# A change to a kernel

A Trainium2 kernel in Tile for eight cores. Each change is traced through the code before it is run; then its result is given, and at the end why.

## The reference

~~~python
import numpy as np
import jax
import jax.numpy as jnp
def _softmax(x, axis=-1):
    return jax.nn.softmax(x, axis=axis)
def _gelu(x):
    return jax.nn.gelu(x, approximate=True)
def _silu(x):
    return jax.nn.silu(x)
def _sigmoid(x):
    return jax.nn.sigmoid(x)
def _layernorm(x, axis=-1, eps=1e-05):
    m = jnp.mean(x, axis=axis, keepdims=True)
    v = jnp.var(x, axis=axis, keepdims=True)
    return (x - m) / jnp.sqrt(v + eps)
def _scatter_add(tgt, idx, src, axis=0):
    return tgt.at[idx].add(src)
def _segment_sum(src, seg, n):
    return jax.ops.segment_sum(src, seg, n)
kernel_name = 'mk_prb_d1_jaxref_r8_dca872'
def setup_float32(seed: int=0):
    np.random.seed(seed)
    _w = jnp.asarray
    def _L0_attn_setup():
        import jax, jax.numpy as jnp
        import numpy as np
        EMB = 128
        HEADS = 16
        HEAD_SIZE = EMB // HEADS
        B, T = (2, 256)
        key = jax.random.key(0)
        k1, k2, k3 = jax.random.split(key, 3)
        x = jax.random.normal(k1, (B, T, EMB), dtype=jnp.float32)
        w_qkv = jax.random.normal(k2, (EMB, 3 * EMB), dtype=jnp.float32) * EMB ** (-0.5)
        w_proj = jax.random.normal(k3, (EMB, EMB), dtype=jnp.float32) * EMB ** (-0.5)
        b_proj = jnp.zeros((EMB,), dtype=jnp.float32)
        return {'x': x, 'w_qkv': w_qkv, 'w_proj': w_proj, 'b_proj': b_proj}
    _L0_attn_in = _L0_attn_setup()
    def _L0_ffn_setup():
        import jax, jax.numpy as jnp
        import numpy as np
        HIDDEN = 128
        INTER = 512
        N_EXPERTS = 8
        TOP_K = 2
        INIT_STD = 0.02
        key = jax.random.key(0)
        ks = jax.random.split(key, 6)
        x = jax.random.normal(ks[0], (2, 128, HIDDEN), dtype=jnp.float32)
        Wg = jax.random.normal(ks[1], (N_EXPERTS, HIDDEN), dtype=jnp.float32) * INIT_STD
        W1 = jax.random.normal(ks[2], (N_EXPERTS, HIDDEN, INTER), dtype=jnp.float32) * INIT_STD
        b1 = jnp.zeros((N_EXPERTS, INTER), dtype=jnp.float32)
        W2 = jax.random.normal(ks[3], (N_EXPERTS, INTER, HIDDEN), dtype=jnp.float32) * INIT_STD
        b2 = jnp.zeros((N_EXPERTS, HIDDEN), dtype=jnp.float32)
        return {'x': x, 'Wg': Wg, 'W1': W1, 'b1': b1, 'W2': W2, 'b2': b2}
    _L0_ffn_in = _L0_ffn_setup()
    _d = {'L0_attn_x': _L0_attn_in['x'], 'L0_attn_w_qkv': _L0_attn_in['w_qkv'], 'L0_attn_w_proj': _L0_attn_in['w_proj'], 'L0_attn_b_proj': _L0_attn_in['b_proj'], 'L0_ffn_Wg': _L0_ffn_in['Wg'], 'L0_ffn_W1': _L0_ffn_in['W1'], 'L0_ffn_b1': _L0_ffn_in['b1'], 'L0_ffn_W2': _L0_ffn_in['W2'], 'L0_ffn_b2': _L0_ffn_in['b2']}
    _x0 = _d['L0_attn_x']
    _d['L0_attn_x'] = jax.random.normal(jax.random.fold_in(jax.random.key(0), 1), (4, 1024, 128), dtype=_x0.dtype)
    del _x0
    return _d
def reference_float32(L0_attn_x, L0_attn_w_qkv, L0_attn_w_proj, L0_attn_b_proj, L0_ffn_Wg, L0_ffn_W1, L0_ffn_b1, L0_ffn_W2, L0_ffn_b2):
    def _L0_attn_ref(x, w_qkv, w_proj, b_proj):
        import jax, jax.numpy as jnp
        import numpy as np
        EMB = 128
        HEADS = 16
        HEAD_SIZE = EMB // HEADS
        B, T = (2, 256)
        Bb, Tt, C = x.shape
        qkv = x @ w_qkv
        q, k, v = jnp.split(qkv, 3, axis=-1)
        q = q.reshape(Bb, Tt, HEADS, HEAD_SIZE).transpose(0, 2, 1, 3)
        k = k.reshape(Bb, Tt, HEADS, HEAD_SIZE).transpose(0, 2, 1, 3)
        v = v.reshape(Bb, Tt, HEADS, HEAD_SIZE).transpose(0, 2, 1, 3)
        scale = HEAD_SIZE ** (-0.5)
        wei = jnp.einsum('bhqd,bhkd->bhqk', q, k) * scale
        causal = jnp.tril(jnp.ones((Tt, Tt), dtype=bool))
        wei = jnp.where(causal, wei, -jnp.inf)
        wei = jax.nn.softmax(wei, axis=-1)
        out = jnp.einsum('bhqk,bhkd->bhqd', wei, v)
        out = out.transpose(0, 2, 1, 3).reshape(Bb, Tt, C)
        out = out @ w_proj + b_proj
        return out
    def _L0_ffn_ref(x, Wg, W1, b1, W2, b2):
        import jax, jax.numpy as jnp
        import numpy as np
        HIDDEN = 128
        INTER = 512
        N_EXPERTS = 8
        TOP_K = 2
        INIT_STD = 0.02
        orig_shape = x.shape
        xt = x.reshape(-1, HIDDEN)
        T = xt.shape[0]
        logits = xt @ Wg.T
        topk_logits, topk_idx = jax.lax.top_k(logits, TOP_K)
        w = jax.nn.softmax(topk_logits, axis=-1)
        rows = jnp.arange(T)[:, None]
        gates = jnp.zeros((T, N_EXPERTS), xt.dtype).at[rows, topk_idx].add(w)
        h = jnp.einsum('th,ehi->tei', xt, W1) + b1
        h = jax.nn.gelu(h, approximate=False)
        o = jnp.einsum('tei,eih->teh', h, W2) + b2
        y = jnp.einsum('te,teh->th', gates, o)
        return y.reshape(orig_shape)
    x = L0_attn_x
    xn = _layernorm(x, axis=-1)
    x = x + _L0_attn_ref(xn, L0_attn_w_qkv, L0_attn_w_proj, L0_attn_b_proj) + _L0_ffn_ref(xn, L0_ffn_Wg, L0_ffn_W1, L0_ffn_b1, L0_ffn_W2, L0_ffn_b2)
    return x
_drawn_inputs = setup_float32
def setup_float32(seed=0):
    import zlib
    import numpy as np
    out = dict(_drawn_inputs(seed))
    spreads = {'L0_attn_b_proj': (0.0, 0.1), 'L0_ffn_b1': (0.0, 0.483), 'L0_ffn_b2': (0.0, 0.1)}
    factors = {}
    for name, (base, spread) in spreads.items():
        noise = np.random.default_rng([zlib.crc32(name.encode()), seed]).standard_normal(out[name].shape)
        drawn = base * np.exp(spread * noise) if base else spread * noise
        out[name] = jnp.asarray(drawn.astype(out[name].dtype))
    for name, factor in factors.items():
        out[name] = (out[name] * factor).astype(out[name].dtype)
    return out
def setup_inputs():
    return {k: jnp.asarray(v).astype(jnp.bfloat16) for k, v in setup_float32(0).items()}
def reference(**inputs):
    out = reference_float32(**{k: v.astype(jnp.float32) for k, v in inputs.items()})
    return jax.tree.map(lambda v: v.astype(jnp.bfloat16), out)
~~~

## The kernel

This version passes the check below. Parts that the changes do not touch are left out, as marked.

~~~python
import contextlib
import concourse.bass as bass
import concourse.tile as tile
from concourse import mybir
from concourse.masks import make_identity
BF = mybir.dt.bfloat16
F32 = mybir.dt.float32
I32 = mybir.dt.int32
ACTF = mybir.ActivationFunctionType
ALU = mybir.AluOpType
ET = mybir.EngineType
AX = mybir.AxisListType
PSUM = bass.MemoryType.PSUM
SCALE = 8 ** -0.5
BOUND = 70.0
CAP = 192
def input_shard_spec():
    return {"L0_attn_x": (("core_a", "core_b"), None, None)}
def kernel(tc, ins, outs):
    nc = tc.nc
    x = ins["L0_attn_x"]
    wqkv, wproj, bproj = ins["L0_attn_w_qkv"], ins["L0_attn_w_proj"], ins["L0_attn_b_proj"]
    Wg, W1, b1, W2, b2 = (ins["L0_ffn_" + k] for k in ("Wg", "W1", "b1", "W2", "b2"))
    out = outs[0]
    with contextlib.ExitStack() as st:
        cst = st.enter_context(tc.tile_pool(name="cst", bufs=1))
        pp = st.enter_context(tc.tile_pool(name="pp", bufs=4))
        sm = st.enter_context(tc.tile_pool(name="sm", bufs=2))
        psS = st.enter_context(tc.tile_pool(name="psS", bufs=2, space=PSUM))
        psA = st.enter_context(tc.tile_pool(name="psA", bufs=1, space=PSUM))
        def misc(shape, dt, name):
            return psA.tile(shape, dt, name=name, tag="misc")
        xin = cst.tile([128, 8, 128], BF, name="xin")
# ... lines 34 to 36 left out
        wq = cst.tile([128, 384], BF, name="wq")
        nc.sync.dma_start(out=wq[:], in_=wqkv[:, :])
        nc.scalar.dma_start(out=xin[:, 4:8, :], in_=xv[1])
        wg = cst.tile([8, 128], BF, name="wg")
        nc.sync.dma_start(out=wg[:], in_=Wg[:, :])
        wp = cst.tile([128, 128], BF, name="wp")
# ... lines 43 to 45 left out
        b2p = cst.tile([9, 128], BF, name="b2p")
        nc.sync.dma_start(out=b2p[0:8, :], in_=b2[:, :])
        nc.sync.dma_start(out=b2p[8:9, :], in_=bproj[:].unsqueeze(0))
        par_sp = nc.sync.partition_id() % 2
        xo = cst.tile([128, 4, 128], BF, name="xo")
        xov = x[0].rearrange("(c p two) d -> two p c d", p=128, two=2)
        nc.sync.dma_start(out=xo[:], in_=xov[bass.ds(par_sp, 1), :, :, :].squeeze(0))
        b1s = cst.tile([8, 512], BF, name="b1s")
        nc.sync.dma_start(out=b1s[:], in_=b1[:, :])
        w1 = cst.tile([128, 8, 512], BF, name="w1")
        w2 = cst.tile([128, 8, 4, 128], BF, name="w2")
        for g in range(2):
            nc.sync.dma_start(out=w1[:, 4 * g:4 * g + 4, :], in_=W1[4 * g:4 * g + 4].rearrange("e h i -> h e i"))
            nc.sync.dma_start(out=w2[:, 4 * g:4 * g + 4], in_=W2[4 * g:4 * g + 4].rearrange("e (p k) h -> p e k h", k=4))
        b1t = cst.tile([128, 8, 4], BF, name="b1t")
        nc.sync.dma_start(out=b1t[:], in_=b1.rearrange("e (p k) -> p e k", k=4), allow_slow_non_contiguous=True)
        regs = {}
        warm = cst.tile([128, 512], BF, name="warm")
        epst = cst.tile([128, 1], F32, name="epst")
        dmy = cst.tile([128, 1], F32, name="dmy")
        iot = cst.tile([128, 258], F32, name="iot")
        nc.gpsimd.iota(iot[:], pattern=[[1, 258]], base=0, channel_multiplier=-1, allow_small_or_imprecise_dtypes=True)
        ident = cst.tile([128, 128], BF, name="ident")
        msk = cst.tile([128, 64], BF, name="msk")
        ut = cst.tile([128, 128], BF, name="ut")
        def first():
            nc.vector.memset(warm[:], 0.0)
            wps = psA.tile([128, 512], F32, name="wps", tag="acc")
            for k in range(11):
                nc.tensor.matmul(wps[:], lhsT=warm[:, 0:128], rhs=warm[:], start=True, stop=True)
            nc.vector.memset(epst[:], 1e-5)
            nc.vector.memset(dmy[:], 0.0)
            regs["v"] = nc.vector.partition_id() % 2
            regs["t"] = nc.tensor.partition_id() % 2
            nc.vector.tensor_scalar(out=ident[:], in0=iot[:, 0:128], scalar1=0.0, scalar2=None, op0=ALU.is_equal)
            nc.vector.tensor_scalar(out=msk[:], in0=iot[:, 0:130].rearrange("p (q two) -> p two q", two=2)[:, bass.ds(regs["v"], 1), 0:64].squeeze(1),
                                    scalar1=0.0, scalar2=None, op0=ALU.is_ge)
        cm = cst.tile([128, 4, 4, 4, 8], BF, name="cm")
        nc.gpsimd.memset(cm[:].bitcast(F32), 0.0)
        for j in range(4):
            nc.gpsimd.memset(cm[:, j, :, j, :], 1.0)
        vz = cst.tile([128, 8, 8, 4, 16], BF, name="vz")
        def vz_fill(g):
            nc.gpsimd.memset(vz[:, 4 * g:4 * g + 4].bitcast(F32), 0.0)
            for kb in range(4 * g, 4 * g + 4):
                nc.gpsimd.memset(vz[:, kb, :, 1:3, 8:16], 1.0)
        wv = cst.tile([128, 8, 2, 8], BF, name="wv")
# ... lines 93 to 95 left out
        ioe = cst.tile([128, 8], F32, name="ioe")
        nc.gpsimd.iota(ioe[:], pattern=[[1, 8]], base=0, channel_multiplier=0, allow_small_or_imprecise_dtypes=True)
        iop = cst.tile([128, 1], F32, name="iop")
        nc.gpsimd.iota(iop[:], pattern=[[1, 1]], base=0, channel_multiplier=1, allow_small_or_imprecise_dtypes=True)
        blk = cst.tile([128, 16], BF, name="blk")
# ... lines 101 to 104 left out
        ios = cst.tile([128, CAP, 8], BF, name="ios")
        nc.gpsimd.iota(ios[:], pattern=[[1, CAP], [0, 8]], base=0, channel_multiplier=0, allow_small_or_imprecise_dtypes=True)
        ones = cst.tile([128, 128], BF, name="ones")
        nc.gpsimd.memset(ones[:], 1.0)
        iop2 = cst.tile([128, 1], F32, name="iop2")
        nc.gpsimd.iota(iop2[0:64, :], pattern=[[1, 1]], base=128, channel_multiplier=1, allow_small_or_imprecise_dtypes=True)
        nc.gpsimd.iota(iop2[64:128, :], pattern=[[1, 1]], base=128, channel_multiplier=1, allow_small_or_imprecise_dtypes=True)
        ohe = cst.tile([8, 8, CAP], BF, name="ohe")
        nc.gpsimd.memset(ohe[:], 1.0)
        nc.gpsimd.affine_select(out=ohe[:], in_=ohe[:], pattern=[[1, 8], [0, CAP]], compare_op=ALU.is_equal, fill=0.0, base=0, channel_multiplier=-1)
        wz = cst.tile([128, 4, 128], BF, name="wz")
        def make_wz():
            nc.vector.tensor_tensor(out=wz[:], in0=cm[:].rearrange("p j a b d -> p j (a b d)"),
                                    in1=wq[:, 0:128].unsqueeze(1).broadcast_to([128, 4, 128]), op=ALU.mult)
        stt = cst.tile([128, 8, 6], F32, name="stt")
        mv = cst.tile([128, 8, 2], F32, name="mv")
        rs = cst.tile([128, 8], F32, name="rs")
        nb = cst.tile([128, 8], F32, name="nb")
        xn = cst.tile([128, 8, 128], BF, name="xn")
        xnT = cst.tile([128, 2, 512], BF, name="xnT")
        kT = cst.tile([128, 1024], BF, name="kT")
        qz = cst.tile([128, 4, 512], BF, name="qz")
        MAGIC = float(0x5f3759df - 0x400000)
        def ln_stats(*js):
            for j in js:
                nc.vector.bn_stats(out=stt[:, j, :], in_=xin[:, j, :])
            for j in js:
                nc.vector.bn_aggr(out=mv[:, j, :], in_=stt[:, j, :])
        def ln_norm_first():
            sd = sm.tile([128, 4], F32, name="sd")
# ... lines 135 to 143 left out
        w4 = cst.tile([128, 4], F32, name="w4")
        si = cst.tile([128, 4], I32, name="si")
        y0 = cst.tile([128, 4], F32, name="y0")
        ya = cst.tile([128, 4], F32, name="ya")
        t4 = cst.tile([128, 4], F32, name="t4")
        def ln_seed():
            nc.vector.tensor_scalar(out=w4[:], in0=mv[:, 4:8, 1], scalar1=1e-5, scalar2=0.5, op0=ALU.add, op1=ALU.mult)
            nc.vector.tensor_scalar(out=si[:], in0=w4[:].bitcast(I32), scalar1=1, scalar2=None, op0=ALU.logical_shift_right)
            nc.vector.tensor_scalar(out=y0[:].bitcast(I32), in0=si[:], scalar1=-1.0, scalar2=MAGIC, op0=ALU.mult, op1=ALU.add)
        def ln_newton(it):
            y, o = (y0[:], ya[:]) if it == 0 else (ya[:], rs[:, 4:8])
            nc.vector.tensor_tensor(out=t4[:], in0=y, in1=y, op=ALU.mult)
            nc.vector.tensor_tensor(out=t4[:], in0=t4[:], in1=w4[:], op=ALU.mult)
            nc.vector.scalar_tensor_tensor(out=o, in0=t4[:], scalar=1.5, in1=y, op0=ALU.subtract, op1=ALU.mult)
        def ln_norm():
            for j in range(4, 8):
                nc.vector.tensor_scalar(out=xn[:, j, :], in0=xin[:, j, :], scalar1=mv[:, j, 0:1], scalar2=rs[:, j:j + 1],
                                        op0=ALU.subtract, op1=ALU.mult)
        def xn_transpose(g):
            tp = misc([128, 512], BF, "tp")
            for j in range(4):
                nc.tensor.transpose(tp[:, 128 * j:128 * j + 128], xn[:, 4 * g + j, :], ident[:])
            return tp
        def xn_evac(g, tp):
            nc.vector.tensor_copy(out=xnT[:, g], in_=tp[:])
        def all_cols(g):
            return xnT[:, g]
        def own_cols(g, par):
            return xnT[:, g].rearrange("c (n two) -> c two n", two=2)[:, bass.ds(par, 1)].squeeze(1)
        def qk(g):
            o = 512 * g
            pk = psS.tile([128, 3, 512], F32, name="pk", tag="S")
            nc.tensor.matmul(pk[:, 0, :], lhsT=wq[:, 128:256], rhs=all_cols(g), start=True, stop=True)
            for j in range(4):
                nc.tensor.matmul(pk[:, 1 + j // 2, 256 * (j % 2):256 * (j % 2) + 256], lhsT=wz[:, j, :], rhs=own_cols(g, regs["t"]), start=True, stop=True)
            return pk
        def qk_evac(g, pk):
            o = 512 * g
            nc.vector.tensor_copy(out=kT[:, o:o + 512], in_=pk[:, 0, :])
            for u in range(2):
                nc.scalar.copy(out=qz[:, 2 * u:2 * u + 2, 256 * g:256 * g + 256], in_=pk[:, 1 + u, :].rearrange("p (j n) -> p j n", j=2))
        def qk_late(g):
            o = 512 * g
            pk = misc([128, 512], F32, "pkl")
            nc.tensor.matmul(pk[:], lhsT=wq[:, 128:256], rhs=all_cols(g), start=True, stop=True)
            nc.vector.tensor_copy(out=kT[:, o:o + 512], in_=pk[:])
            for u in range(2):
                pk = misc([128, 2, 256], F32, "pkq")
                for j in range(2):
                    nc.tensor.matmul(pk[:, j, :], lhsT=wz[:, 2 * u + j, :], rhs=own_cols(g, regs["t"]), start=True, stop=True)
                nc.vector.tensor_copy(out=qz[:, 2 * u:2 * u + 2, 256 * g:256 * g + 256], in_=pk[:])
        def vv(g):
            o = 512 * g
            pv = misc([128, 4, 128], F32, "pv")
            for k in range(4):
                nc.tensor.matmul(pv[:, k, :], lhsT=all_cols(g)[:, 128 * k:128 * k + 128], rhs=wv[:].rearrange("c a s d -> c (a s d)"), start=True, stop=True)
            nc.vector.tensor_copy(out=vz[:, 4 * g:4 * g + 4, :, 1:3, 0:8].rearrange("p k a s d -> p (k a) s d"),
                                  in_=pv[:].rearrange("p k (a s d) -> p (k a) s d", s=2, d=8))
        xq = cst.tile([128, 512], BF, name="xq")
        gt = cst.tile([128, 4, 9], F32, name="gt")
        gT = cst.tile([9, 512], BF, name="gT")
        pm = cst.tile([128, 4, 8], BF, name="pm")
        sel = cst.tile([128, 4, 8], BF, name="sel")
        gb = cst.tile([128, 4, 9], BF, name="gb")
        cnt = cst.tile([1, 1], F32, name="cnt")
        D = [cst.tile([128, CAP, 8], BF, name="D%d" % c) for c in range(4)]
        xno = cst.tile([128, 4, 128], BF, name="xno")
        xg = cst.tile([128, 8, CAP], BF, name="xg")
        gs = cst.tile([128, 12], F32, name="gs")
        pT = cst.tile([8, 512], BF, name="pT")
        pb = cst.tile([128, 8, 512], BF, name="pb")
        pr = cst.tile([128, 4, 512], BF, name="pr")
        GT = cst.tile([128, 12, 512], BF, name="GT")
        osb = cst.tile([128, 12, 128], BF, name="osb")
        pdr = nc.dram_tensor("pos_rows", [8, 512], BF)
        unsafe = cst.tile([1, 1], I32, name="unsafe")
        def gating():
            for g in range(2):
                nc.vector.tensor_copy(out=xq[:, 256 * g:256 * g + 256], in_=own_cols(g, regs["v"]))
            wgT = cst.tile([128, 8], BF, name="wgT")
            tg = misc([128, 8], BF, "tg")
            nc.tensor.transpose(tg[:], wg[:], ident[0:8, 0:8])
            nc.vector.tensor_copy(out=wgT[:], in_=tg[:])
            pg = misc([128, 4, 8], F32, "pg")
            for c in range(4):
                nc.tensor.matmul(pg[:, c, :], lhsT=xq[:, 128 * c:128 * (c + 1)], rhs=wgT[:], start=True, stop=True)
            lg = cst.tile([128, 4, 8], F32, name="lg")
            nc.vector.tensor_copy(out=lg[:], in_=pg[:])
            mx = cst.tile([128, 4, 8], F32, name="mx")
            mi = cst.tile([128, 4, 8], mybir.dt.uint32, name="mi")
            for c in range(4):
                nc.vector.max(out=mx[:, c, :], in_=lg[:, c, :])
                nc.vector.max_index(out=mi[:, c, :], in_max=mx[:, c, :], in_values=lg[:, c, :])
            mif = cst.tile([128, 4, 2], F32, name="mif")
            nc.vector.tensor_copy(out=mif[:], in_=mi[:, :, 0:2])
            dl = cst.tile([128, 4], F32, name="dl")
            nc.vector.tensor_tensor(out=dl[:], in0=mx[:, :, 1], in1=mx[:, :, 0], op=ALU.subtract)
            ed = cst.tile([128, 4], F32, name="ed")
            nc.scalar.activation(out=ed[:], in_=dl[:], func=ACTF.Exp)
            wt = cst.tile([128, 4, 2], F32, name="wt")
            e1 = cst.tile([128, 4], F32, name="e1")
            nc.vector.tensor_scalar(out=e1[:], in0=ed[:], scalar1=1.0, scalar2=None, op0=ALU.add)
            nc.vector.reciprocal(out=wt[:, :, 0], in_=e1[:])
            nc.vector.tensor_tensor(out=wt[:, :, 1], in0=wt[:, :, 0], in1=ed[:], op=ALU.mult)
            nc.gpsimd.memset(gt[:], 1.0)
            oh = cst.tile([128, 2, 4, 8], F32, name="oh")
            og = cst.tile([128, 2, 4, 8], F32, name="og")
            for k in range(2):
                nc.vector.tensor_tensor(out=oh[:, k], in0=ioe[:].unsqueeze(1).broadcast_to([128, 4, 8]),
                                        in1=mif[:, :, k].unsqueeze(2).broadcast_to([128, 4, 8]), op=ALU.is_equal)
                nc.vector.tensor_tensor(out=og[:, k], in0=oh[:, k], in1=wt[:, :, k].unsqueeze(2).broadcast_to([128, 4, 8]), op=ALU.mult)
            nc.vector.tensor_tensor(out=gt[:, :, 0:8], in0=og[:, 0], in1=og[:, 1], op=ALU.add)
            nc.vector.tensor_copy(out=gb[:], in_=gt[:])
            tgt = misc([9, 512], BF, "tgt")
            for c in range(4):
                nc.tensor.transpose(tgt[:, 128 * c:128 * (c + 1)], gb[:, c, :], ident[:])
            nc.vector.tensor_copy(out=gT[:], in_=tgt[:])
            nc.vector.tensor_scalar(out=ut[:], in0=iot[:, 0:128], scalar1=0.0, scalar2=None, op0=ALU.is_ge)
            nc.vector.tensor_tensor(out=sel[:], in0=oh[:, 0], in1=oh[:, 1], op=ALU.add)
            pc = misc([128, 5, 8], F32, "pc")
            nc.tensor.matmul(pc[:, 0:4, :], lhsT=ut[:], rhs=sel[:], start=True, stop=False, skip_group_check=True)
            for c in range(4):
                nc.tensor.matmul(pc[:, c + 1:5, :], lhsT=ones[:], rhs=sel[:, c, :].unsqueeze(1).broadcast_to([128, 4 - c, 8]),
                                 start=False, stop=(c == 3), skip_group_check=True)
            pmf = cst.tile([128, 4, 8], F32, name="pmf")
            nc.vector.tensor_tensor(out=pmf[:], in0=pc[:, 0:4, :], in1=sel[:], op=ALU.mult)
            nc.vector.tensor_reduce(out=cnt[:], in_=pc[0:1, 4, :], axis=AX.X, op=ALU.max)
            nc.vector.tensor_scalar(out=pm[:], in0=pmf[:], scalar1=-1.0, scalar2=250.0, op0=ALU.add, op1=ALU.min)
        def dispatch():
            tpm = misc([8, 512], BF, "tpm")
            for c in range(4):
                nc.tensor.transpose(tpm[:, 128 * c:128 * (c + 1)], pm[:, c, :], ident[:])
            nc.vector.tensor_copy(out=pT[:], in_=tpm[:])
            nc.sync.dma_start(out=pdr[:, :], in_=pT[:])
            nc.sync.dma_start(out=pb[:], in_=pdr[:, :].unsqueeze(0).broadcast_to([128, 8, 512]))
            prv = pdr[:, :].rearrange("(u v) n -> v u n", v=2)
            for v in range(2):
                nc.sync.dma_start(out=pr[64 * v:64 * v + 64], in_=prv[v].unsqueeze(0).broadcast_to([64, 4, 512]))
            txo = misc([128, 4, 128], BF, "txo")
            for c in range(4):
                nc.tensor.transpose(txo[:, c, :], xq[:, 128 * c:128 * c + 128], ident[:])
            nc.vector.tensor_copy(out=xno[:], in_=txo[:])
            for c in range(4):
                nc.vector.tensor_tensor(out=D[c][:], in0=ios[:], in1=pm[:, c, :].unsqueeze(1).broadcast_to([128, CAP, 8]), op=ALU.is_equal)
        def dispatch_mm():
            for b in range(3):
                px = misc([128, 64, 8], F32, "px")
                for c in range(4):
                    nc.tensor.matmul(px[:], lhsT=xno[:, c, :], rhs=D[c][:, 64 * b:64 * b + 64, :], start=(c == 0), stop=(c == 3))
                nc.vector.tensor_copy(out=xg[:, :, 64 * b:64 * b + 64].rearrange("p e s -> p s e"), in_=px[:])
        def slot_gates():
            gsp = misc([128, 12], F32, "gsp")
            for e in range(8):
                for c in range(4):
                    nc.tensor.matmul(gsp[:, e:e + 1], lhsT=D[c][:, 0:128, e], rhs=gb[:, c, e:e + 1], start=(c == 0), stop=(c == 3))
            for e in range(8):
                v, t = e % 2, 8 + e // 2
                for c in range(4):
                    nc.tensor.matmul(gsp[64 * v:64 * v + 64, t:t + 1], lhsT=D[c][:, 128:CAP, e], rhs=gb[:, c, e:e + 1], start=(c == 0), stop=(c == 3),
                                     tile_position=(0, 64 * v))
            nc.vector.tensor_copy(out=gs[:], in_=gsp[:])
        def make_GT():
            nc.vector.tensor_scalar(out=GT[:, 0:8, :], in0=pb[:], scalar1=iop[:, 0:1], scalar2=None, op0=ALU.is_equal)
            nc.vector.tensor_scalar(out=GT[:, 8:12, :], in0=pr[:], scalar1=iop2[:, 0:1], scalar2=None, op0=ALU.is_equal)
        gel = [cst.tile([128, 4, CAP], BF, name="gel%d" % e) for e in range(8)]
        def up(e):
            ph = psS.tile([128, 3, 512], F32, name="ph", tag="S")
            for k in range(4):
                o = ph[:, k // 2, CAP * (k % 2):CAP * (k % 2) + CAP]
                nc.tensor.matmul(o, lhsT=b1s[:].rearrange("e (p k) -> e k p", k=4)[:, k, :], rhs=ohe[:, e, :], start=True, stop=False)
                nc.tensor.matmul(o, lhsT=w1[:, e, :].rearrange("h (p k) -> h k p", k=4)[:, k, :], rhs=xg[:, e, :], start=False, stop=True)
            return ph
        def gelu(e, ph):
            nc.scalar.activation(out=gel[e][:].rearrange("p (a b) s -> p a (b s)", b=2), in_=ph[:, 0:2, 0:2 * CAP], func=ACTF.Gelu)
        def down(q):
            po = misc([128, 4, 128], F32, "po")
            for a in range(4):
                t = 4 * q + a
                if t < 8:
                    for k in range(4):
                        nc.tensor.matmul(po[:, a, :], lhsT=gel[t][:, k, 0:128], rhs=w2[:, t, k, :], start=(k == 0), stop=(k == 3))
                else:
                    for v in range(2):
                        e = 2 * (t - 8) + v
                        for k in range(4):
                            nc.tensor.matmul(po[64 * v:64 * v + 64, a, :], lhsT=gel[e][:, k, 128:CAP], rhs=w2[:, e, k, :], start=(k == 0), stop=(k == 3),
                                             tile_position=(0, 64 * v))
            nc.vector.tensor_tensor(out=osb[:, 4 * q:4 * q + 4, :], in0=po[:], in1=gs[:, 4 * q:4 * q + 4].unsqueeze(2).broadcast_to([128, 4, 128]), op=ALU.mult)
        def guard():
            am = cst.tile([128, 6], F32, name="am")
            for j in range(4):
                nc.vector.tensor_reduce(out=am[:, j:j + 1], in_=qz[:, j, :], axis=AX.X, op=ALU.max, apply_absolute_value=True)
            nc.vector.tensor_reduce(out=am[:, 4:5], in_=kT[:], axis=AX.X, op=ALU.max, apply_absolute_value=True)
            nc.vector.tensor_reduce(out=am[:, 5:6], in_=am[:, 0:4], axis=AX.X, op=ALU.max)
            qk1 = cst.tile([128, 1], BF, name="qk1")
            nc.vector.tensor_tensor(out=qk1[:], in0=am[:, 4:5], in1=am[:, 5:6], op=ALU.mult)
            ph = misc([1, 16], F32, "phb")
            nc.tensor.matmul(ph[:], lhsT=qk1[:], rhs=blk[:], start=True, stop=True)
            bm = cst.tile([1, 1], F32, name="bm")
            nc.vector.tensor_reduce(out=bm[:], in_=ph[:], axis=AX.X, op=ALU.max)
            ok = cst.tile([1, 2], F32, name="ok")
            nc.vector.tensor_scalar(out=ok[:, 0:1], in0=bm[:], scalar1=BOUND / SCALE, scalar2=None, op0=ALU.is_le)
            nc.vector.tensor_scalar(out=ok[:, 1:2], in0=cnt[:], scalar1=CAP + 0.5, scalar2=None, op0=ALU.is_le)
            nc.vector.tensor_tensor(out=ok[:, 0:1], in0=ok[:, 0:1], in1=ok[:, 1:2], op=ALU.mult)
            nc.vector.tensor_scalar(out=unsafe[:], in0=ok[:, 0:1], scalar1=0.0, scalar2=None, op0=ALU.is_equal)
        SEG = [(0, 256), (256, 128), (384, 128)]
        def banks_of(sg):
            f = [([(i, j, k, 128 * k, 128) for k in range(4)], 512, None) for j in range(4) for i in range(4)]
            if sg == 0:
                return ([([(i, j, 3, 0, 64), (i, j, 1, 64, 192), (i, j, 0, 256, 256)], 512, "X") for j in range(4) for i in range(4)]
# ... lines 354 to 358 left out
        def sets_of(sg):
            b = banks_of(sg)
            return [b[a:a + 3] for a in range(0, len(b), 3)]
        def do_S(sg, s):
            ps = psS.tile([128, 3, 512], F32, name="ps", tag="S")
            q1 = sum(SEG[sg])
            for k in range(max(len(l[0]) for l in s)):
                for b, l in enumerate(s):
                    if k < len(l[0]):
                        i, j, kb, col, n = l[0][k]
                        nc.tensor.matmul(ps[:, b, col:col + n], lhsT=kT[32 * i:32 * i + 32, 128 * kb:128 * kb + 128],
                                         rhs=qz[32 * i:32 * i + 32, j, q1 - n:q1], start=True, stop=True)
            return ps
        def runs(s):
            b = 0
            while b < len(s):
                e = b
                while e < len(s) and s[e][1:] == s[b][1:]:
                    e += 1
                yield b, e, s[b][1], s[b][2]
                b = e
        def do_exp(sg, s, ps):
            pt = pp.tile([128, 3, 512], BF, name="pt", tag="pt")
# ... lines 382 to 416 left out
        oT = [cst.tile([128, 128], BF, name="oT%d" % c) for c in range(4)]
        def attn_out(sg, acc):
            nq = SEG[sg][1]
            ncq = nq // 128
            aS = sm.tile([128, 2, 2, 128], BF, name="aS")
# ... lines 422 to 427 left out
            tq = misc([128, 32, 16], BF, "tq") if sg < 2 else psS.tile([128, 32, 16], BF, name="tq2", tag="S")
# ... lines 429 to 433 left out
            rec = sm.tile([128, 32], F32, name="rec")
            nc.vector.reciprocal(out=rec[:, 0:n], in_=tq[:, 0:n, 8])
            on = sm.tile([128, 32, 8], BF, name="on")
            nc.vector.tensor_tensor(out=on[:, 0:n], in0=tq[:, 0:n, 0:8], in1=rec[:, 0:n].unsqueeze(2).broadcast_to([128, n, 8]), op=ALU.mult)
            to = misc([128, 2, 128], BF, "to") if sg < 2 else psS.tile([128, 2, 128], BF, name="to2", tag="S")
# ... lines 439 to 442 left out
        yb = cst.tile([128, 4, 128], BF, name="yb")
        def combine_pre(c):
            py = misc([128, 128], F32, "py")
            nc.tensor.matmul(py[:], lhsT=ident[:], rhs=xo[:, c, :], start=True, stop=False)
            nc.tensor.matmul(py[:], lhsT=gT[:, 128 * c:128 * c + 128], rhs=b2p[:], start=False, stop=False)
            for t in range(12):
                nc.tensor.matmul(py[:], lhsT=GT[:, t, 128 * c:128 * c + 128], rhs=osb[:, t, :], start=False, stop=False)
            return py
        def combine_post(c, py):
            nc.tensor.matmul(py[:], lhsT=oT[c][:], rhs=wp[:], start=False, stop=True)
            nc.vector.tensor_copy(out=yb[:, c, :], in_=py[:])
        def slow():
            nmask = cst.tile([128, 1024], F32, name="nmask")
            kq = cst.tile([128, 1024], F32, name="kq")
            ysl = cst.tile([128, 4, 128], F32, name="ysl")
            sS = cst.tile([128, 1024], F32, name="sS")
            pS = cst.tile([128, 1024], BF, name="pS")
            pTs = cst.tile([128, 8, 128], BF, name="pTs")
            s4 = cst.tile([128, 4], F32, name="s4")
            qa = cst.tile([128, 512], BF, name="qa")
            qc = cst.tile([128, 128], BF, name="qc")
            qh = cst.tile([128, 128], BF, name="qh")
            osl = cst.tile([128, 128], BF, name="osl")
            oTs = cst.tile([128, 128], BF, name="oTs")
            vs = cst.tile([128, 8, 16, 8], BF, name="vs")
            bs = cst.tile([128, 16], F32, name="bs")
            gsx = cst.tile([128, 4, 512], BF, name="gsx")
            b1f = cst.tile([128, 8, 4], F32, name="b1f")
            nc.vector.tensor_copy(out=b1f[:], in_=b1t[:])
            for jh in range(2):
                nc.vector.tensor_copy(out=bs[:, 8 * jh:8 * jh + 8].rearrange("p (i jl) -> p i jl", jl=2),
                                      in_=blk[:].rearrange("p (i jh jl) -> p jh i jl", i=4, jh=2)[:, jh])
                for i in range(4):
                    for jl in range(2):
                        nc.vector.tensor_copy(out=vs[:, :, 8 * jh + 2 * i + jl, :], in_=vz[:, :, 2 * i + jh, 2 - jl, 0:8])
            nc.vector.tensor_tensor(out=qa[:], in0=qz[:, 0, :], in1=qz[:, 1, :], op=ALU.add)
            nc.vector.tensor_tensor(out=qa[:], in0=qa[:], in1=qz[:, 2, :], op=ALU.add)
            nc.vector.tensor_tensor(out=qa[:], in0=qa[:], in1=qz[:, 3, :], op=ALU.add)
            for a in range(4):
                nc.vector.tensor_scalar(out=kq[:, 256 * a:256 * a + 256], in0=iot[:, bass.ds(1 - regs["v"], 256)], scalar1=iop[:, 0:1], scalar2=256.0 * a - 1.0,
                                        op0=ALU.subtract, op1=ALU.add)
            nc.vector.memset(ysl[:], 0.0)
            gsl = cst.tile([128, 4, 8], F32, name="gsl")
            b1e = cst.tile([128, 4], F32, name="b1e")
            nc.vector.tensor_copy(out=gsl[:], in_=gt[:, :, 0:8])
            with tc.For_i(0, 8, 1) as e:
                nc.vector.tensor_copy(out=b1e[:], in_=b1f[:, bass.ds(e, 1), :].squeeze(1))
                w1e = w1[:, bass.ds(e, 1), :].squeeze(1).rearrange("h (p k) -> h k p", k=4)
                for hf in range(2):
                    ph = psS.tile([128, 3, 512], F32, name="phs", tag="S")
                    for q in range(2):
                        nc.tensor.matmul(ph[:, q, :], lhsT=w1e[:, 2 * hf + q, :], rhs=xq[:], start=True, stop=True)
                        nc.scalar.activation(out=gsx[:, 2 * hf + q, :], in_=ph[:, q, :], func=ACTF.Gelu, bias=b1e[:, 2 * hf + q:2 * hf + q + 1])
                for c in range(4):
                    po = misc([128, 128], F32, "pos")
                    for ic in range(4):
                        nc.tensor.matmul(po[:], lhsT=gsx[:, ic, 128 * c:128 * c + 128], rhs=w2[:, bass.ds(e, 1), ic, :].squeeze(1), start=(ic == 0), stop=(ic == 3))
                    nc.vector.scalar_tensor_tensor(out=ysl[:, c, :], in0=po[:], scalar=gsl[:, c, bass.ds(e, 1)], in1=ysl[:, c, :], op0=ALU.mult, op1=ALU.add)
            with tc.For_i(0, 4, 1) as c:
                nc.vector.tensor_scalar(out=nmask[:], in0=kq[:], scalar1=0.0, scalar2=-1e30, op0=ALU.is_gt, op1=ALU.mult)
                nc.vector.tensor_scalar(out=kq[:], in0=kq[:], scalar1=-256.0, scalar2=None, op0=ALU.add)
                nc.vector.tensor_copy(out=qc[:], in_=qa[:, bass.ds(128 * c, 128)])
                with tc.For_i(0, 16, 1) as s:
                    nc.vector.tensor_scalar(out=qh[:], in0=qc[:], scalar1=bs[:, bass.ds(s, 1)], scalar2=None, op0=ALU.mult)
                    ps = psS.tile([128, 3, 512], F32, name="pss", tag="S")
# ... lines 508 to 526 left out
                py = misc([128, 128], F32, "pys")
                nc.tensor.matmul(py[:], lhsT=ident[:], rhs=xo[:, bass.ds(c, 1), :].squeeze(1), start=True, stop=False)
                nc.tensor.matmul(py[:], lhsT=gT[:, bass.ds(128 * c, 128)], rhs=b2p[:], start=False, stop=False)
                nc.tensor.matmul(py[:], lhsT=oTs[:], rhs=wp[:], start=False, stop=True)
                yc = ysl[:, bass.ds(c, 1), :].squeeze(1)
                nc.vector.tensor_tensor(out=yc, in0=yc, in1=py[:], op=ALU.add)
            nc.vector.tensor_copy(out=xo[:], in_=ysl[:])
            nc.vector.memset(gs[:], 0.0)
            nc.vector.memset(gT[:], 0.0)
            nc.vector.memset(wp[:], 0.0)
            nc.vector.memset(qz[:], 0.0)
            for c in range(3):
                nc.vector.memset(oT[c][:], 0.0)
        class Attn:
            def __init__(self):
                self.todo = [(sg, s) for sg in range(3) for s in sets_of(sg)]
                self.first = [next(n for n, t in enumerate(self.todo) if t[0] == sg) for sg in range(3)]
                self.n = 0
                self.ps = None
                self.acc = None
            def run(self, upto, prefetch=True):
                while self.n < upto:
                    n, (sg, s) = self.n, self.todo[self.n]
                    ps = self.ps if self.ps is not None else do_S(sg, s)
                    self.ps = None
                    if n in self.first:
                        self.acc = psA.tile([128, 512], F32, name="acc", tag="acc")
                    pt = do_exp(sg, s, ps)
                    if n + 1 < len(self.todo) and (n + 1 < upto or prefetch):
                        self.ps = do_S(*self.todo[n + 1])
                    do_PV(sg, s, pt, self.acc)
                    if n + 1 in self.first:
                        attn_out(sg, self.acc)
                    self.n += 1
        def send(cc, every, sem, c):
            return cc.remote_dma_broadcast_einops(every[:].rearrange("p b t f -> p (b t) f"), yb[:, c, :], remote_sem=sem, repeat="R p f -> S p R f")
        def recv_store(cc, every, sem, inc, c):
            cc.wait_inc(sem, inc, acquire=[every[:]])
            nc.sync.dma_start(out=out[:, 256 * c:256 * c + 256, :].rearrange("b (p t) d -> p b (t d)", t=2),
                              in_=every[:].rearrange("p b t f -> p b (t f)"))
        at = Attn()
        total = len(at.todo)
        with tc.manual_schedule(engines={ET.DVE, ET.PE, ET.Activation}):
# ... lines 570 to 572 left out
            make_wz()
            tp = xn_transpose(0)
            ln_stats(5)
            xn_evac(0, tp)
            pk = qk(0)
            ln_stats(6, 7)
            ln_seed()
            qk_evac(0, pk)
            vv(0)
            at.ps = do_S(0, at.todo[0][1])
            ln_newton(0)
            ln_newton(1)
            ln_norm()
            tp = xn_transpose(1)
            xn_evac(1, tp)
            at.run(1)
            qk_late(1)
            at.run(2)
            vv(1)
        at.run(3)
        gating()
        dispatch()
        at.run(5)
        guard()
        at.run(at.first[1])
        dispatch_mm()
        slot_gates()
        make_GT()
        at.run(at.first[2], prefetch=False)
        flag = nc.values_load(unsafe[0:1, 0:1], min_val=0, max_val=1)
        with tc.If(flag != 0, preferred_fallthrough_block=False):
            slow()
        for e in range(8):
            gelu(e, up(e))
        every = [cst.tile([128, 4, 2, 128], BF, name="every%d" % c) for c in range(4)]
        with tc.collective(replica_groups=[list(range(8))], shared_outs=[e[:] for e in every], sems=4) as cc:
            sems = cc.sems
            at.run(at.first[2] + 2)
            for q in range(3):
                down(q)
                at.run(at.n + 1)
            for c in range(4):
                if c == 3:
                    at.run(total - 1)
                py = combine_pre(c)
                if c == 3:
# ... lines 619 to 626 left out
~~~

## The check

Each version is built for the chip and then run in the instruction-level simulator with its race detector on. The run must end, and the outputs must be finite and agree with the reference within bounds. A version can fail by a data race, a semaphore race, a deadlock, NaN or inf, wrong values, a read of memory that it has not written, or a refusal by the build. The simulator fills memory that was never written with NaN and refuses most reads of bytes that still belong to an earlier tile. Tile gives a tile its slot at its first write; tiles of one tag take their slots in the order in which the code first writes them, while other ready work may be reordered; a deadlock over slots is found when the kernel is built.

## Change 1, to the kernel above

~~~diff
--- before.py
+++ after.py
@@ -50,15 +50,14 @@
         xo = cst.tile([128, 4, 128], BF, name="xo")
         xov = x[0].rearrange("(c p two) d -> two p c d", p=128, two=2)
         nc.sync.dma_start(out=xo[:], in_=xov[bass.ds(par_sp, 1), :, :, :].squeeze(0))
-        b1s = cst.tile([8, 512], BF, name="b1s")
-        nc.sync.dma_start(out=b1s[:], in_=b1[:, :])
+        b1s = cst.tile([128, 512], BF, name="b1s")
+        nc.gpsimd.memset(b1s[:].bitcast(F32), 0.0)
+        nc.sync.dma_start(out=b1s[0:8, :], in_=b1[:, :])
         w1 = cst.tile([128, 8, 512], BF, name="w1")
         w2 = cst.tile([128, 8, 4, 128], BF, name="w2")
         for g in range(2):
             nc.sync.dma_start(out=w1[:, 4 * g:4 * g + 4, :], in_=W1[4 * g:4 * g + 4].rearrange("e h i -> h e i"))
-            nc.sync.dma_start(out=w2[:, 4 * g:4 * g + 4], in_=W2[4 * g:4 * g + 4].rearrange("e (p k) h -> p e k h", k=4))
-        b1t = cst.tile([128, 8, 4], BF, name="b1t")
-        nc.sync.dma_start(out=b1t[:], in_=b1.rearrange("e (p k) -> p e k", k=4), allow_slow_non_contiguous=True)
+            nc.sync.dma_start(out=w2[:, 4 * g:4 * g + 4], in_=W2[4 * g:4 * g + 4].rearrange("e (k p) h -> p e k h", p=128))
         regs = {}
         warm = cst.tile([128, 512], BF, name="warm")
         epst = cst.tile([128, 1], F32, name="epst")
@@ -70,13 +69,13 @@
         ut = cst.tile([128, 128], BF, name="ut")
         def first():
             nc.vector.memset(warm[:], 0.0)
+            regs["t"] = nc.tensor.partition_id() % 2
             wps = psA.tile([128, 512], F32, name="wps", tag="acc")
-            for k in range(11):
+            for k in range(9):
                 nc.tensor.matmul(wps[:], lhsT=warm[:, 0:128], rhs=warm[:], start=True, stop=True)
             nc.vector.memset(epst[:], 1e-5)
             nc.vector.memset(dmy[:], 0.0)
             regs["v"] = nc.vector.partition_id() % 2
-            regs["t"] = nc.tensor.partition_id() % 2
             nc.vector.tensor_scalar(out=ident[:], in0=iot[:, 0:128], scalar1=0.0, scalar2=None, op0=ALU.is_equal)
             nc.vector.tensor_scalar(out=msk[:], in0=iot[:, 0:130].rearrange("p (q two) -> p two q", two=2)[:, bass.ds(regs["v"], 1), 0:64].squeeze(1),
                                     scalar1=0.0, scalar2=None, op0=ALU.is_ge)
@@ -109,7 +108,7 @@
         iop2 = cst.tile([128, 1], F32, name="iop2")
         nc.gpsimd.iota(iop2[0:64, :], pattern=[[1, 1]], base=128, channel_multiplier=1, allow_small_or_imprecise_dtypes=True)
         nc.gpsimd.iota(iop2[64:128, :], pattern=[[1, 1]], base=128, channel_multiplier=1, allow_small_or_imprecise_dtypes=True)
-        ohe = cst.tile([8, 8, CAP], BF, name="ohe")
+        ohe = cst.tile([128, 8, CAP], BF, name="ohe")
         nc.gpsimd.memset(ohe[:], 1.0)
         nc.gpsimd.affine_select(out=ohe[:], in_=ohe[:], pattern=[[1, 8], [0, CAP]], compare_op=ALU.is_equal, fill=0.0, base=0, channel_multiplier=-1)
         wz = cst.tile([128, 4, 128], BF, name="wz")
@@ -209,13 +208,14 @@
         D = [cst.tile([128, CAP, 8], BF, name="D%d" % c) for c in range(4)]
         xno = cst.tile([128, 4, 128], BF, name="xno")
         xg = cst.tile([128, 8, CAP], BF, name="xg")
-        gs = cst.tile([128, 12], F32, name="gs")
+        gbx = cst.tile([128, 8, 512], BF, name="gbx")
+        grx = cst.tile([128, 4, 512], BF, name="grx")
         pT = cst.tile([8, 512], BF, name="pT")
         pb = cst.tile([128, 8, 512], BF, name="pb")
         pr = cst.tile([128, 4, 512], BF, name="pr")
         GT = cst.tile([128, 12, 512], BF, name="GT")
         osb = cst.tile([128, 12, 128], BF, name="osb")
-        pdr = nc.dram_tensor("pos_rows", [8, 512], BF)
+        pdr = [nc.dram_tensor("slot_rows%d" % k, [8, 512], BF) for k in range(2)]
         unsafe = cst.tile([1, 1], I32, name="unsafe")
         def gating():
             for g in range(2):
@@ -274,11 +274,12 @@
             for c in range(4):
                 nc.tensor.transpose(tpm[:, 128 * c:128 * (c + 1)], pm[:, c, :], ident[:])
             nc.vector.tensor_copy(out=pT[:], in_=tpm[:])
-            nc.sync.dma_start(out=pdr[:, :], in_=pT[:])
-            nc.sync.dma_start(out=pb[:], in_=pdr[:, :].unsqueeze(0).broadcast_to([128, 8, 512]))
-            prv = pdr[:, :].rearrange("(u v) n -> v u n", v=2)
-            for v in range(2):
-                nc.sync.dma_start(out=pr[64 * v:64 * v + 64], in_=prv[v].unsqueeze(0).broadcast_to([64, 4, 512]))
+            for dr, src, full, half in ((pdr[0], pT[:], pb, pr), (pdr[1], gT[0:8, :], gbx, grx)):
+                nc.sync.dma_start(out=dr[:, :], in_=src)
+                nc.sync.dma_start(out=full[:], in_=dr[:, :].unsqueeze(0).broadcast_to([128, 8, 512]))
+                prv = dr[:, :].rearrange("(u v) n -> v u n", v=2)
+                for v in range(2):
+                    nc.sync.dma_start(out=half[64 * v:64 * v + 64], in_=prv[v].unsqueeze(0).broadcast_to([64, 4, 512]))
             txo = misc([128, 4, 128], BF, "txo")
             for c in range(4):
                 nc.tensor.transpose(txo[:, c, :], xq[:, 128 * c:128 * c + 128], ident[:])
@@ -291,27 +292,19 @@
                 for c in range(4):
                     nc.tensor.matmul(px[:], lhsT=xno[:, c, :], rhs=D[c][:, 64 * b:64 * b + 64, :], start=(c == 0), stop=(c == 3))
                 nc.vector.tensor_copy(out=xg[:, :, 64 * b:64 * b + 64].rearrange("p e s -> p s e"), in_=px[:])
-        def slot_gates():
-            gsp = misc([128, 12], F32, "gsp")
-            for e in range(8):
-                for c in range(4):
-                    nc.tensor.matmul(gsp[:, e:e + 1], lhsT=D[c][:, 0:128, e], rhs=gb[:, c, e:e + 1], start=(c == 0), stop=(c == 3))
-            for e in range(8):
-                v, t = e % 2, 8 + e // 2
-                for c in range(4):
-                    nc.tensor.matmul(gsp[64 * v:64 * v + 64, t:t + 1], lhsT=D[c][:, 128:CAP, e], rhs=gb[:, c, e:e + 1], start=(c == 0), stop=(c == 3),
-                                     tile_position=(0, 64 * v))
-            nc.vector.tensor_copy(out=gs[:], in_=gsp[:])
         def make_GT():
             nc.vector.tensor_scalar(out=GT[:, 0:8, :], in0=pb[:], scalar1=iop[:, 0:1], scalar2=None, op0=ALU.is_equal)
             nc.vector.tensor_scalar(out=GT[:, 8:12, :], in0=pr[:], scalar1=iop2[:, 0:1], scalar2=None, op0=ALU.is_equal)
+        def gate_GT():
+            nc.vector.tensor_tensor(out=GT[:, 0:8, :], in0=GT[:, 0:8, :], in1=gbx[:], op=ALU.mult)
+            nc.vector.tensor_tensor(out=GT[:, 8:12, :], in0=GT[:, 8:12, :], in1=grx[:], op=ALU.mult)
         gel = [cst.tile([128, 4, CAP], BF, name="gel%d" % e) for e in range(8)]
         def up(e):
             ph = psS.tile([128, 3, 512], F32, name="ph", tag="S")
             for k in range(4):
                 o = ph[:, k // 2, CAP * (k % 2):CAP * (k % 2) + CAP]
-                nc.tensor.matmul(o, lhsT=b1s[:].rearrange("e (p k) -> e k p", k=4)[:, k, :], rhs=ohe[:, e, :], start=True, stop=False)
-                nc.tensor.matmul(o, lhsT=w1[:, e, :].rearrange("h (p k) -> h k p", k=4)[:, k, :], rhs=xg[:, e, :], start=False, stop=True)
+                nc.tensor.matmul(o, lhsT=b1s[:, 128 * k:128 * k + 128], rhs=ohe[:, e, :], start=True, stop=False)
+                nc.tensor.matmul(o, lhsT=w1[:, e, 128 * k:128 * k + 128], rhs=xg[:, e, :], start=False, stop=True)
             return ph
         def gelu(e, ph):
             nc.scalar.activation(out=gel[e][:].rearrange("p (a b) s -> p a (b s)", b=2), in_=ph[:, 0:2, 0:2 * CAP], func=ACTF.Gelu)
@@ -328,13 +321,23 @@
                         for k in range(4):
                             nc.tensor.matmul(po[64 * v:64 * v + 64, a, :], lhsT=gel[e][:, k, 128:CAP], rhs=w2[:, e, k, :], start=(k == 0), stop=(k == 3),
                                              tile_position=(0, 64 * v))
-            nc.vector.tensor_tensor(out=osb[:, 4 * q:4 * q + 4, :], in0=po[:], in1=gs[:, 4 * q:4 * q + 4].unsqueeze(2).broadcast_to([128, 4, 128]), op=ALU.mult)
+            nc.vector.tensor_copy(out=osb[:, 4 * q:4 * q + 4, :], in_=po[:])
         def guard():
             am = cst.tile([128, 6], F32, name="am")
-            for j in range(4):
-                nc.vector.tensor_reduce(out=am[:, j:j + 1], in_=qz[:, j, :], axis=AX.X, op=ALU.max, apply_absolute_value=True)
-            nc.vector.tensor_reduce(out=am[:, 4:5], in_=kT[:], axis=AX.X, op=ALU.max, apply_absolute_value=True)
-            nc.vector.tensor_reduce(out=am[:, 5:6], in_=am[:, 0:4], axis=AX.X, op=ALU.max)
+            qa = cst.tile([128, 512], BF, name="qa")
+            kk = cst.tile([128, 1024], BF, name="kk")
+            for g in range(2):
+                nc.gpsimd.tensor_tensor(out=kk[:, 512 * g:512 * g + 512], in0=kT[:, 512 * g:512 * g + 512], in1=kT[:, 512 * g:512 * g + 512], op=ALU.mult)
+            nc.gpsimd.tensor_tensor(out=qa[:], in0=qz[:, 0, :], in1=qz[:, 1, :], op=ALU.add)
+            nc.gpsimd.tensor_tensor(out=qa[:], in0=qa[:], in1=qz[:, 2, :], op=ALU.add)
+            nc.gpsimd.tensor_tensor(out=qa[:], in0=qa[:], in1=qz[:, 3, :], op=ALU.add)
+            nc.gpsimd.tensor_tensor(out=qa[:], in0=qa[:], in1=qa[:], op=ALU.mult)
+            for t, w in ((kk, 512), (qa, 256)):
+                while w >= 64:
+                    nc.vector.tensor_tensor(out=t[:, 0:w], in0=t[:, 0:w], in1=t[:, w:2 * w], op=ALU.max)
+                    w //= 2
+            nc.vector.tensor_reduce(out=am[:, 4:5], in_=kk[:, 0:64], axis=AX.X, op=ALU.max)
+            nc.vector.tensor_reduce(out=am[:, 5:6], in_=qa[:, 0:64], axis=AX.X, op=ALU.max)
             qk1 = cst.tile([128, 1], BF, name="qk1")
             nc.vector.tensor_tensor(out=qk1[:], in0=am[:, 4:5], in1=am[:, 5:6], op=ALU.mult)
             ph = misc([1, 16], F32, "phb")
@@ -342,7 +345,7 @@
             bm = cst.tile([1, 1], F32, name="bm")
             nc.vector.tensor_reduce(out=bm[:], in_=ph[:], axis=AX.X, op=ALU.max)
             ok = cst.tile([1, 2], F32, name="ok")
-            nc.vector.tensor_scalar(out=ok[:, 0:1], in0=bm[:], scalar1=BOUND / SCALE, scalar2=None, op0=ALU.is_le)
+            nc.vector.tensor_scalar(out=ok[:, 0:1], in0=bm[:], scalar1=(BOUND / SCALE) ** 2 / 8 if BOUND > 0 else -1.0, scalar2=None, op0=ALU.is_le)
             nc.vector.tensor_scalar(out=ok[:, 1:2], in0=cnt[:], scalar1=CAP + 0.5, scalar2=None, op0=ALU.is_le)
             nc.vector.tensor_tensor(out=ok[:, 0:1], in0=ok[:, 0:1], in1=ok[:, 1:2], op=ALU.mult)
             nc.vector.tensor_scalar(out=unsafe[:], in0=ok[:, 0:1], scalar1=0.0, scalar2=None, op0=ALU.is_equal)
@@ -459,7 +462,7 @@
             pS = cst.tile([128, 1024], BF, name="pS")
             pTs = cst.tile([128, 8, 128], BF, name="pTs")
             s4 = cst.tile([128, 4], F32, name="s4")
-            qa = cst.tile([128, 512], BF, name="qa")
+            qa = cst.tile([128, 512], BF, name="qas")
             qc = cst.tile([128, 128], BF, name="qc")
             qh = cst.tile([128, 128], BF, name="qh")
             osl = cst.tile([128, 128], BF, name="osl")
@@ -468,7 +471,10 @@
             bs = cst.tile([128, 16], F32, name="bs")
             gsx = cst.tile([128, 4, 512], BF, name="gsx")
             b1f = cst.tile([128, 8, 4], F32, name="b1f")
-            nc.vector.tensor_copy(out=b1f[:], in_=b1t[:])
+            tb = misc([128, 4, 8], BF, "tb")
+            for k in range(4):
+                nc.tensor.transpose(tb[:, k, :], b1s[0:8, 128 * k:128 * k + 128], ident[0:8, 0:8])
+            nc.vector.tensor_copy(out=b1f[:], in_=tb[:].rearrange("p k e -> p e k"))
             for jh in range(2):
                 nc.vector.tensor_copy(out=bs[:, 8 * jh:8 * jh + 8].rearrange("p (i jl) -> p i jl", jl=2),
                                       in_=blk[:].rearrange("p (i jh jl) -> p jh i jl", i=4, jh=2)[:, jh])
@@ -487,11 +493,11 @@
             nc.vector.tensor_copy(out=gsl[:], in_=gt[:, :, 0:8])
             with tc.For_i(0, 8, 1) as e:
                 nc.vector.tensor_copy(out=b1e[:], in_=b1f[:, bass.ds(e, 1), :].squeeze(1))
-                w1e = w1[:, bass.ds(e, 1), :].squeeze(1).rearrange("h (p k) -> h k p", k=4)
+                w1e = w1[:, bass.ds(e, 1), :].squeeze(1)
                 for hf in range(2):
                     ph = psS.tile([128, 3, 512], F32, name="phs", tag="S")
                     for q in range(2):
-                        nc.tensor.matmul(ph[:, q, :], lhsT=w1e[:, 2 * hf + q, :], rhs=xq[:], start=True, stop=True)
+                        nc.tensor.matmul(ph[:, q, :], lhsT=w1e[:, 256 * hf + 128 * q:256 * hf + 128 * q + 128], rhs=xq[:], start=True, stop=True)
                         nc.scalar.activation(out=gsx[:, 2 * hf + q, :], in_=ph[:, q, :], func=ACTF.Gelu, bias=b1e[:, 2 * hf + q:2 * hf + q + 1])
                 for c in range(4):
                     po = misc([128, 128], F32, "pos")
@@ -531,7 +537,8 @@
                 yc = ysl[:, bass.ds(c, 1), :].squeeze(1)
                 nc.vector.tensor_tensor(out=yc, in0=yc, in1=py[:], op=ALU.add)
             nc.vector.tensor_copy(out=xo[:], in_=ysl[:])
-            nc.vector.memset(gs[:], 0.0)
+            nc.vector.memset(gbx[:], 0.0)
+            nc.vector.memset(grx[:], 0.0)
             nc.vector.memset(gT[:], 0.0)
             nc.vector.memset(wp[:], 0.0)
             nc.vector.memset(qz[:], 0.0)
@@ -575,28 +582,28 @@
             ln_stats(5)
             xn_evac(0, tp)
             pk = qk(0)
-            ln_stats(6, 7)
-            ln_seed()
+            ln_stats(6)
             qk_evac(0, pk)
             vv(0)
             at.ps = do_S(0, at.todo[0][1])
-            ln_newton(0)
-            ln_newton(1)
-            ln_norm()
-            tp = xn_transpose(1)
-            xn_evac(1, tp)
-            at.run(1)
-            qk_late(1)
-            at.run(2)
-            vv(1)
+            ln_stats(7)
+            ln_seed()
+        at.run(1)
+        ln_newton(0)
+        ln_newton(1)
+        ln_norm()
+        tp = xn_transpose(1)
+        xn_evac(1, tp)
+        at.run(2)
+        qk_late(1)
         at.run(3)
+        vv(1)
         gating()
         dispatch()
         at.run(5)
         guard()
         at.run(at.first[1])
         dispatch_mm()
-        slot_gates()
         make_GT()
         at.run(at.first[2], prefetch=False)
         flag = nc.values_load(unsafe[0:1, 0:1], min_val=0, max_val=1)
@@ -607,6 +614,7 @@
         every = [cst.tile([128, 4, 2, 128], BF, name="every%d" % c) for c in range(4)]
         with tc.collective(replica_groups=[list(range(8))], shared_outs=[e[:] for e in every], sems=4) as cc:
             sems = cc.sems
+            gate_GT()
             at.run(at.first[2] + 2)
             for q in range(3):
                 down(q)
~~~

### Trace

1. Hunks in diff order.
- `b1s` grows from 8 to 128 partitions, with a GpSimd memset before its DMA. `w2` loads as "(k p)" and `b1t` goes.
- `first()`: the tensor `partition_id` moves up, and warm-up matmuls drop from 11 to 9.
- `ohe` grows to 128 partitions.
- `gs` goes; `gbx` and `grx` come. `pdr` becomes two DRAM tensors.
- `dispatch` loops over positions and gates. `slot_gates` goes; `gate_GT` comes.
- `up` slices `b1s` and `w1` contiguously. `down` ends in a plain copy.
- `guard` squares on GpSimd, folds on VectorE and uses a new bound.
- `slow`: tile `qas`, PSUM tile `tb` (tag "misc"), contiguous `w1e`, memsets of `gbx` and `grx`.
- Main order: the manual region ends after `ln_seed()`; the Newton steps, `qk_late` and `vv(1)` move among the `at.run` calls.

2. Is `b1s` fully defined for K=128? The memset view is [128,256] fp32, so all 1024 bytes of each partition are zero. The DMA then writes rows 0:8, and Tile orders that overlap. `ohe` is set to 1.0 on 128 partitions. The select keeps entries where e - p = 0, so partitions 8..127 become 0.0. The product over rows 8..127 is 0·0, and rows 0..7 give b1[e]. Operands are lhsT [128,128] and rhs [128,192], and the output is 192 columns inside one bank. No NaN can enter.

3. Do the intermediate-index permutations still agree? For k=0, `b1s[:, 0:128]` and `w1[:, e, 0:128]` put unit i=p on partition p. For k=3 it is i=384+p. `gel[e][:, k, :]` keeps that k, since bank k//2 and column CAP·(k%2) unfold to k=2a+b. `w2[:, e, k, :]` is now W2[e, 128k+p], so `down` contracts equal units. In the DMA, the e step is 65536 elements and the k step 16384, with four k; e and k merge into one dimension, and each run is 128 contiguous elements. Source and destination shapes match.

4. Does the group order in a bank stay sound? In `up`, region k=0 opens and closes before k=1 opens in the same bank. The Trainium skill's PSUM page says `first_mm` clears bits and not data, so the closed sums at columns 0..191 survive the next start. Columns are disjoint. `down` keeps its matmuls, and every partition of each `po[:, a, :]` is written: 128 rows for t<8, two halves of 64 otherwise. `tensor_copy` reads that PSUM into SBUF bf16, which VectorE may do.

5. Are the gates moved correctly? `gT` [9,512] is written in `gating` from the transposed `gb`; rows 0:8 are the experts, row 8 is the constant. `slot_rows1` gets rows 0:8. For e=0 and e=7, `gbx[p, e, n]` is gate[e, n] on every partition. In `grx`, "(u v)" gives partition half v and index u expert 2u+v. `pr` has the same layout, and `down` places expert 2(t-8)+v in half v. So `GT` holds gate where position equals slot, and zero elsewhere. Scaling `GT` instead of `osb` gives the same product up to bf16 rounding.

6. Could a broadcast read its DRAM rows before they land? The two tensors have different names, and each write precedes its reads in the code. The DMA page says two DMAs on one queue are not ordered, so a completion wait is needed. Tile records the write to `dr[:, :]` and the later reads as dependencies and emits that wait. The DMA reading `gT` precedes the `slow` memset of `gT`, another tracked hazard.

7. Does `gate_GT` run between the right neighbours? `make_GT` writes all twelve tiles of `GT` before the If, and `gate_GT` multiplies tiles 0:8 and 8:12 in place, before any `combine_pre`. Input and output addresses coincide exactly, with no partial overlap. If `slow` ran, `gbx` and `grx` are zero, `GT` becomes zero, and `osb` stays finite. The old zeroing of `gs` is thereby replaced in full.

8. Does the guard's fold cover every column? `kk`: w=512, 256, 128, 64, then 32 stops; columns 0:64 remain. `qa`: 256, 128, 64; again 0:64. `kT[:, 0:1024]` and `qz[:, :, 0:512]` are complete, because `qk_late(1)` comes before `guard`. `am` columns 0..3 are now unwritten, but only 4:5 and 5:6 are read. GpSimd touches only SBUF, as its rules demand. The GpSimd page warns that consecutive Pool instructions do not synchronise the cores; here each partition is read on the core that wrote it, and Tile orders the dependence besides.

9. Is the new bound equivalent? `cm` gives each j one head in four, so the sum over j is q exactly. Per head, (sum of |k||q|)² is at most 8 times the sum of k²q², so the limit (BOUND/SCALE)²/8, about 4900, is conservative. With q and k near unit variance, maxima near 3.4 give about 8·11·12, near 1000. The flag stays 0, and a flag of 1 would only choose the slow path.

10. Is `slow` still buildable? `tb[:, k, :]` is a [128,8] bf16 transpose of `b1s[0:8, ...]`, with matching dtype and 8×8 identity; 8 elements at 16-byte offsets are whole aligned words. `b1f[p, e, k]` becomes b1[e, 128k+p], matching the new `w1e` columns 256·hf+128·q. `tb` is read before "pos" claims the slot. `qas` avoids sharing the one slot of `qa`. The hidden attention lines in `slow` cannot be checked.

11. Does the reordered start read group 1 too early? Segment 0 has own queries 0..255, tokens below 512. Its printed banks alone are 16, so six sets or more; `at.run(3)` and its prefetch of set 3 stay in segment 0. The printed entries use blocks 0, 1 and 3, all within `kT[:, 0:512]`, and `qz[..., 0:256]`, written by `qk_evac(0)`. Values come from `vv(0)`. `qk_late(1)` and `vv(1)` precede `at.run(at.first[1])`, whose prefetch first touches segment 1. `ln_seed` follows `ln_stats(5)`, (6) and (7); index 4 lies in the hidden lines before both orders.

12. Can the slots lock? "misc" has one slot: `vv(0)`'s `pv`, then `tp`, `pkl`, two `pkq`, `pv`, then `gating`'s tiles. Each is evacuated by a VectorE copy whose inputs do not need a later misc tile. `tp` waits on `ln_norm`, which needs none. "S" has two: `pk` frees after `qk_evac(0)`, set 0 takes one, and the prefetch of set 1 the other. "acc" passes from `wps` to segment 0. PSUM remains 6+1+1 banks.

13. Is space at risk? Added are 8192+4096+1024+2048 bytes, some 15 KiB. The visible tiles sum to roughly 170 KiB before it, leaving about 20 KiB under 208.

14. Weighing: no fault was found. The riskiest new access is the broadcast from `slot_rows1` into `gbx`; it is closed by the tracked write `nc.sync.dma_start(out=dr[:, :], in_=src)` and by `gT` being filled in `gating`. The forecast is a pass, with the remaining doubt in the hidden lines and in work moved out of the manual region.

Verdict before the run: it passes the check (chance of passing: 86 in 100).

### Result

The version passed the check.

## Why change 1 passed

A near version gave wrong values:

~~~text
AssertionError: relative error 9.612481e-02 > 2e-2
assert 0.09612480572453239 < 0.02
~~~

From that version to this one:

~~~diff
--- before.py
+++ after.py
@@ -51,6 +51,7 @@
         xov = x[0].rearrange("(c p two) d -> two p c d", p=128, two=2)
         nc.sync.dma_start(out=xo[:], in_=xov[bass.ds(par_sp, 1), :, :, :].squeeze(0))
-        b1s = cst.tile([8, 512], BF, name="b1s")
-        nc.sync.dma_start(out=b1s[:], in_=b1[:, :])
+        b1s = cst.tile([128, 512], BF, name="b1s")
+        nc.gpsimd.memset(b1s[:].bitcast(F32), 0.0)
+        nc.sync.dma_start(out=b1s[0:8, :], in_=b1[:, :])
         w1 = cst.tile([128, 8, 512], BF, name="w1")
         w2 = cst.tile([128, 8, 4, 128], BF, name="w2")
@@ -108,5 +109,5 @@
         nc.gpsimd.iota(iop2[0:64, :], pattern=[[1, 1]], base=128, channel_multiplier=1, allow_small_or_imprecise_dtypes=True)
         nc.gpsimd.iota(iop2[64:128, :], pattern=[[1, 1]], base=128, channel_multiplier=1, allow_small_or_imprecise_dtypes=True)
-        ohe = cst.tile([8, 8, CAP], BF, name="ohe")
+        ohe = cst.tile([128, 8, CAP], BF, name="ohe")
         nc.gpsimd.memset(ohe[:], 1.0)
         nc.gpsimd.affine_select(out=ohe[:], in_=ohe[:], pattern=[[1, 8], [0, CAP]], compare_op=ALU.is_equal, fill=0.0, base=0, channel_multiplier=-1)
@@ -473,5 +474,5 @@
             tb = misc([128, 4, 8], BF, "tb")
             for k in range(4):
-                nc.tensor.transpose(tb[:, k, :], b1s[:, 128 * k:128 * k + 128], ident[0:8, 0:8])
+                nc.tensor.transpose(tb[:, k, :], b1s[0:8, 128 * k:128 * k + 128], ident[0:8, 0:8])
             nc.vector.tensor_copy(out=b1f[:], in_=tb[:].rearrange("p k e -> p e k"))
             for jh in range(2):
@@ -586,7 +587,7 @@
             vv(0)
             at.ps = do_S(0, at.todo[0][1])
-        ln_stats(7)
+            ln_stats(7)
+            ln_seed()
         at.run(1)
-        ln_seed()
         ln_newton(0)
         ln_newton(1)
@@ -614,4 +615,5 @@
         with tc.collective(replica_groups=[list(range(8))], shared_outs=[e[:] for e in every], sems=4) as cc:
             sems = cc.sems
+            gate_GT()
             at.run(at.first[2] + 2)
             for q in range(3):
~~~

The change takes the gates out of `down`, which now ends in `nc.vector.tensor_copy(out=osb[:, 4 * q:4 * q + 4, :], in_=po[:])`. `make_GT` writes only 0 or 1, and `combine_pre` multiplies `GT` by `osb`. On the fast path the W2 products are therefore gated by one line alone (the b2 term keeps its gates through `gT`): the call `gate_GT()` before `at.run(at.first[2] + 2)`. It multiplies tiles 0:8 by `gbx` and 8:12 by `grx` in place, after `make_GT` and before any `combine_pre`. Both buffers carry `gT[0:8, :]` in the layouts of `pb` and `pr`, so each selected slot receives its own expert's gate.

The near version lacks that call. Every token adds its two experts' W2 products at weight 1 instead of softmax weights that sum to 1. The result is finite and wrong, as "relative error 9.612481e-02 > 2e-2" says. The other differing lines leave values alone: `b1s` and `ohe` gain zero products, the transpose reads the same 8 rows, and `ln_seed()` still follows `ln_stats(7)` and precedes `ln_newton(0)`. No run isolates the call, but the code leaves no other cause. The deciding rule comes from the code: a factor that varies along the contracted dimension, once removed from one operand, must be applied to the other before the product. A chip run was not run.

The trace in hindsight. The forecast was right. Steps 5 and 7 decided it: gate layout, then the place of `gate_GT` between `make_GT` and `combine_pre`. Step 13 is off: "The visible tiles sum to roughly 170 KiB before it" recounts to about 163 KiB from the printed shapes; the added 15360 bytes are right, and the margin over the printed tiles is somewhat larger than claimed. Step 12's "Each is evacuated by a VectorE copy" is not exact: `gating`'s `pc` is read by a VectorE `tensor_tensor` and a `tensor_reduce`, which need no later misc tile either, so its conclusion holds. The limit 4900, the 16 printed banks in six sets or more and the fold to columns 0:64 recount correctly. Step 9's size of the maxima was a guess. Steps 10 and 11 leaned partly on left-out lines; the pass settles the early-read, slot and space doubts for the simulator.

To carry over. When a change moves a scale factor from one operand of a product to the other, find the call, not only the definition, that applies it before the first product, and check that its layout matches the operand it scales.
